# A change to a kernel

A Trainium2 kernel in raw Bass. Each change is traced through the code before it is run; then its result is given, and at the end why.

## The inputs

The reference program's inputs, by name, type and shape:

~~~text
x: float32 [3125, 256]
src: int32 [100000]
dst: int32 [100000]
node_type_24: int32 [3125]
L0_gnn_emb: float32 [24, 256]
L0_gnn_le_W1: float32 [1024, 512]
L0_gnn_le_b1: float32 [1024]
L0_gnn_ln_g: float32 [1024]
L0_gnn_ln_b: float32 [1024]
L0_gnn_le_W2: float32 [256, 1024]
L0_gnn_le_b2: float32 [256]
L0_gnn_W1: float32 [256, 256]
L0_gnn_al1: float32 [4, 64]
L0_gnn_ar1: float32 [4, 64]
L0_gnn_b1: float32 [256]
L0_gnn_W2: float32 [256, 256]
L0_gnn_al2: float32 [4, 64]
L0_gnn_ar2: float32 [4, 64]
L0_gnn_b2: float32 [256]
L0_ffn_gate_w: float32 [256, 8]
L0_ffn_gate_b: float32 [8]
L0_ffn_w1: float32 [8, 256, 1024]
L0_ffn_b1: float32 [8, 1024]
L0_ffn_w2: float32 [8, 1024, 256]
L0_ffn_b2: float32 [8, 256]
L1_gnn_W_w: float32 [256, 256]
L1_gnn_W_b: float32 [256]
L1_gnn_U_w: float32 [256, 256]
L1_gnn_U_b: float32 [256]
L1_gnn_V_w: float32 [256, 256]
L1_gnn_V_b: float32 [256]
L1_gnn_attn_l: float32 [256]
L1_gnn_attn_r: float32 [256]
L1_gnn_gamma: float32 [256]
L1_gnn_beta: float32 [256]
L1_ffn_W1: float32 [256, 1024]
L1_ffn_b1: float32 [1024]
L1_ffn_Wg: float32 [1024, 8]
L1_ffn_bg: float32 [8]
L1_ffn_Wd: float32 [8, 1024, 256]
L1_ffn_bd: float32 [8, 256]
~~~

## The kernel

This version passes the check below. Parts that the changes do not touch are left out, as marked.

~~~python
from contextlib import ExitStack
import numpy as np
import concourse.bass as bass
from concourse import mybir
F32 = mybir.dt.float32
BF16 = mybir.dt.bfloat16
I32 = mybir.dt.int32
U32 = mybir.dt.uint32
ALU = mybir.AluOpType
ACT = mybir.ActivationFunctionType
AX = mybir.AxisListType
ds = bass.ds
P = 128
N = 3125
D = 256
NB = -(-N // P)
NP = NB * P
TAIL = N - (NB - 1) * P
E = 100000
EC = -(-E // P)
ET = 4
# ... lines 22 to 34 left out
CAP = max(1, -(-5 * N // (4 * NE)))
CS = -(-CAP // P) * P
TP = P // 2
TF = CAP // P
LEFT = CAP - TF * P
QK = 3
NX = NE * CS // P
NT = -(-(N + NE * (TP - 1)) // P)
TW = D + H
SPREAD = 20.0
# ... lines 45 to 51 stand in the diff
NL = 4
CK = NB * CW
SPAN = [(0, 8), (2, 12), (6, 16), (8, 20)]
FULL = ET - 1
SPAN_AT = [NB * sum(hi - lo for lo, hi in SPAN[:j]) for j in range(ET)]
RW = SPAN_AT[FULL] + CK
CN = N + CW + 3
# ... lines 59 to 62 left out
NDC = -(-N // DC)
# ... lines 64 to 67 left out
QC = QR + QM
QB = -(-N // 32)
# ... lines 70 to 108 left out
def alloc(nc, ctx, stage=""):
    def sb(name, shape, dt=F32):
        return ctx.enter_context(nc.sbuf_tensor(stage + name, shape, dt))
    def ps(name, shape, dt=F32):
        return ctx.enter_context(nc.psum_tensor(stage + name, shape, dt))
# ... lines 114 to 120 left out
    def sem(name):
        sems.append(nc.alloc_semaphore(stage + name))
        return sems[-1]
    return sb, ps, sem
def ln_stats(nc, v, act_std, X, mv, st, rstd, s_st, s_var, s_std, eps):
    with v.Fori(0, NB) as b:
        nc.vector.bn_stats(st[:, ds(b * 6, 6)], X[:, ds(b * D, D)]).then_inc(s_st, 1)
# ... lines 128 to 141 left out
class Tables:
    def __init__(self, nc, C, A, sb, sem, p, room):
        self.nc, self.C, self.A, self.p = nc, C, A, p
# ... lines 145 to 165 left out
    def gpsimd(self):
        self.nc.gpsimd.iota(self.gidi[:, :], pattern=[[P, GC]], base=0, channel_multiplier=1).then_inc(self.s_gid, 1)
# ... lines 168 to 229 left out
def stage_sort(nc, C, A):
    with ExitStack() as ctx:
        sb, ps, sem = alloc(nc, ctx, "sort_")
# ... lines 233 to 236 left out
        cnt = sb("cnt", [P, NB]); base = sb("base", [P, NB]); tri = sb("tri", [P, P]); onesq = sb("onesq", [P, P])
# ... lines 238 to 241 left out
        s_pairs = sem("s_pairs"); s_e = sem("s_e"); s_tri = sem("s_tri"); s_cnt = sem("s_cnt"); s_base = sem("s_base"); s_v = sem("s_v")
        s_mine = sem("s_mine"); s_run = sem("s_run"); s_place = sem("s_place"); s_done = sem("s_done")
        s_cp = sem("s_cp"); s_sc = [sem(f"s_sc{k}") for k in range(2)]; s_go = sem("s_go"); s_n = sem("s_n"); s_d = sem("s_d"); s_first = sem("s_first")
        def if_unsorted(eng):
            return eng.If(eng.value_load(C.unsorted[0:1, 0:1], min_val=0, max_val=1) == 1)
        with nc.Block(no_gpsimd_drain=True) as block:
# ... lines 248 to 252 left out
            def _(gp):
                with if_unsorted(gp):
                    nc.gpsimd.iota(ei[:, :], pattern=[[1, EC]], base=0, channel_multiplier=EC).then_inc(s_e, 1)
# ... lines 256 to 260 left out
                    def scatter(c, k):
                        nc.gpsimd.tensor_copy(to[k][:, :], placei[:, ds(c, 1)]).then_inc(s_cp, 1)
                        nc.gpsimd.tensor_copy(pair[k][:, :], pairs[:, ds(c, 1), :].rearrange("p c t -> p (c t)")).then_inc(s_cp, 1)
# ... lines 264 to 275 left out
            def _(v):
                with if_unsorted(v):
                    nc.vector.memset(onesq[:, :], 1.0).then_inc(s_cnt, 1)
# ... lines 279 to 282 left out
                    nc.vector.tensor_tensor(cnt[:, :], below[:, 1:NB + 1], below[:, 0:NB], ALU.subtract).then_inc(s_cnt, 1)
# ... lines 284 to 296 left out
                    with v.Fori(0, NB) as b:
                        nc.vector.tensor_scalar(mine[:, :], blk[:, :], C.iota[:, ds(b, 1)], None, ALU.is_equal).then_inc(s_mine, 1)
# ... lines 299 to 301 left out
                        nc.vector.scalar_tensor_tensor(out=run[:, :], in0=run[:, :], scalar=base[:, ds(b, 1)], in1=mine[:, :],
# ... lines 303 to 308 left out
            def _(pe):
                with if_unsorted(pe):
                    pe.wait_ge(s_tri, 2)
                    pe.wait_ge(s_cnt, 2)
                    nc.tensor.matmul(p_base[:, 0:NB], tri[:, :], cnt[:, :], start=True, stop=True).then_inc(s_base, 1)
# ... lines 314 to 321 left out
            t = nc.tensor.matmul(p[:, m * 2 * H:(m + 1) * 2 * H], w_rows[:, kc, m * P:m * P + P], alr[:, kc, :], start=(kc == 0), stop=(kc == KC - 1))
    t.then_inc(s_done, 1)
def when_near(C, eng, want):
    return eng.If(eng.value_load(C.near[0:1, 0:1], min_val=0, max_val=1) == want)
def stage_encode_count(nc, C, A):
    with ExitStack() as ctx:
        sb, ps, sem = alloc(nc, ctx, "encode_")
# ... lines 329 to 335 stand in the diff
            sb, ps, sem = alloc(nc, early, "prep_")
            room = C.feat[:, :]
            srcs = room[:, 0:EC].bitcast(I32); dsts = room[:, EC:2 * EC].bitcast(I32); pairs = room[:, 2 * EC:4 * EC].bitcast(I32).rearrange("p (c t) -> p c t", t=2)
            falls = room[:, 4 * EC:5 * EC]; spare = room[:, 5 * EC:NB * H * HW]; st = srcs.bitcast(F32)
            prd = spare[0:CP, 0:2 * EG].bitcast(I32).rearrange("p (i e) -> p i e", i=2); ramp = spare[:, 2 * EG:2 * EG + CK].bitcast(I32); b1 = spare[0:1, 2 * EG + CK:2 * EG + CK + F]
            padpair = sb("padpair", [P, QC, 2], I32); following = sb("following", [P, 1], I32); labi = sb("labi", [NB, P], I32); labf = sb("labf", [NB, P])
            onesq = sb("onesq", [P, P]); iotai = sb("iotai", [P, P], I32); wrong = sb("wrong", [P, 1]); zcol = sb("zcol", [P, 1])
            prs = sb("prs", [CP, 2, EG], I32)
            hi = sb("hi", [CP, 2, EG], I32); d0 = sb("d0", [CP, 2]); rel = sb("rel", [CP, 2, EG]); low = sb("low", [CP, 2, EG]); key = sb("key", [CP, 2, EG])
            same = hi[:, :, 0:EG - RUN + 1].bitcast(F32); reach = sb("reach", [CP, 2, ET]); begins = sb("begins", [CP, 2, ET]); upper = sb("upper", [CP, ET]); lower = sb("lower", [CP, ET]); runs = sb("runs", [CP, 2]); bad = sb("bad", [CP, 1])
# ... lines 346 to 362 left out
            lastp = CG // 2 - 1
            lastn = E - (CG - 1) * EG
            even = CP // 16 * 16
            with nc.Block(no_gpsimd_drain=True) as block:
                @block.sync
                def _(sp):
                    by_group = [(A[name][0:CP * EG].rearrange("(p e) -> p e", e=EG), A[name][CP * EG:(CG - 1) * EG].rearrange("(p e) -> p e", e=EG)) for name in ("dst", "src")]
# ... lines 370 to 373 left out
                    for t, name, halves in ((prd, "dst", by_group[0]), (prs, "src", by_group[1])):
                        sp.dma_start(t[even:CP, 0, :], halves[0][even:CP, :]).then_inc(s_pr, 16)
                        sp.dma_start(t[even:lastp, 1, :], halves[1][even:lastp, :]).then_inc(s_pr, 16)
                        sp.dma_start(t[lastp:lastp + 1, 1, 0:lastn], A[name][(CG - 1) * EG:E].rearrange("(p e) -> p e", p=1)).then_inc(s_pr, 16)
# ... lines 378 to 401 left out
                def _(gp):
                    nc.gpsimd.memset(C.ident[:, :], 0.0).then_inc(s_pool, 1)
                    nc.gpsimd.iota(iotai[:, :], pattern=[[1, P]], base=0, channel_multiplier=0).then_inc(s_pool, 1)
# ... lines 405 to 407 left out
                    nc.gpsimd.iota(ramp, pattern=[[1, CK]], base=0, channel_multiplier=0).then_inc(s_pool, 1)
# ... lines 409 to 413 left out
                def _(v):
                    nc.vector.memset(prd[even:CP, :, :], -1).then_inc(s_z, 1)
                    nc.vector.memset(prs[even:CP, :, :], 0).then_inc(s_z, 1)
# ... lines 417 to 421 left out
                    nc.vector.memset(following[:, :], N).then_inc(s_ze, 1)
# ... lines 423 to 432 left out
                    nc.vector.tensor_copy(C.iota[:, :], iotai[:, :]).then_inc(s_c, 1)
                    nc.vector.tensor_scalar(C.bigi[:, :], C.ident[:, :], BIG, None, ALU.mult).then_inc(s_c, 1)
                    nc.vector.tensor_copy(C.identb[:, :], C.ident[:, :]).then_inc(s_c, 1)
                    nc.vector.tensor_copy(ramp16[:, :], ramp).then_inc(s_c, 1)
                    v.wait_ge(s_c, 1)
                    v.wait_ge(s_stk, 2)
                    nc.vector.tensor_copy(iotaS[:, :].rearrange("p (s n) -> p s n", n=QP)[:, :, 0:NC],
                                          C.iota[:, 0:NC].unsqueeze(1).broadcast_to([P, 3, NC])).then_inc(s_stk, 1)
# ... lines 441 to 457 left out
                    nc.vector.tensor_copy(d0i[:, :], p_m[0:1, 0:CG]).then_inc(s_v, 1)
                    v.wait_ge(s_turn, 1)
                    nc.vector.tensor_copy(keyT[:, :, :], p_k[:, :, 0:ET * CP]).then_inc(s_tab, 1)
# ... lines 461 to 463 left out
                    nc.vector.tensor_tensor(same, rel[:, :, 0:EG - RUN + 1], rel[:, :, RUN - 1:EG], ALU.is_equal).then_inc(s_bad, 1)
                    v.wait_ge(s_turn, 2)
                    nc.vector.tensor_copy(lowT[:, :, :], p_k[:, :, 0:ET * CP]).then_inc(s_tab, 1)
# ... lines 467 to 469 left out
                    nc.vector.tensor_tensor(begins[:, :, :], starts, lower[:, :].unsqueeze(1).broadcast_to([CP, 2, ET]), ALU.is_lt).then_inc(s_bad, 1)
# ... lines 471 to 474 left out
                    nc.vector.tensor_tensor(reach[:, :, :], reach[:, :, :], upper[:, :].unsqueeze(1).broadcast_to([CP, 2, ET]), ALU.is_ge).then_inc(s_bad, 1)
# ... lines 476 to 481 left out
                    nc.vector.tensor_tensor(reach[:, :, :], reach[:, :, :], runs[:, :].unsqueeze(2).broadcast_to([CP, 2, ET]), ALU.max).then_inc(s_bad, 1)
# ... lines 483 to 501 left out
                    nc.vector.tensor_scalar(ranked[:, :], C.unsorted[:, :], 0.0, None, ALU.is_equal).then_inc(s_g, 1)
                    v.wait_ge(s_g, 2)
                    nc.vector.scalar_tensor_tensor(out=C.dense_ok[:, :], in0=p_m[:, 0:1], scalar=0.0, in1=ranked[:, :], op0=ALU.is_equal, op1=ALU.mult).then_inc(s_g, 1)
# ... lines 505 to 508 left out
                def _(act):
                    act.wait_ge(s_zx, 2)
                    act.dma_start(labi[0:NB - 1, :], A["node_type_24"][0:(NB - 1) * P].rearrange("(b p) -> b p", p=P)).then_inc(s_lab, 16)
                    act.dma_start(labi[NB - 1:NB, 0:TAIL], A["node_type_24"][(NB - 1) * P:N].rearrange("(a p) -> a p", a=1)).then_inc(s_lab, 16)
                    act.dma_start(C.X[0:TAIL // 16 * 16, (NB - 1) * D:NB * D], A["x"][(NB - 1) * P:(NB - 1) * P + TAIL // 16 * 16, :]).then_inc(s_x, 16)
                    act.dma_start(C.X[TAIL // 16 * 16:TAIL, (NB - 1) * D:NB * D], A["x"][(NB - 1) * P + TAIL // 16 * 16:N, :]).then_inc(s_x, 16)
# ... lines 515 to 517 left out
                    flat = C.cnt[:, :, :].rearrange("p b d -> p (b d)").bitcast(F32)
                    cuts = [k * (words // 4) for k in range(4)] + [words]
                    for k in range(4):
                        nc.scalar.copy(flat[:, cuts[k]:cuts[k + 1]], zcol[:, 0:1].broadcast_to([P, cuts[k + 1] - cuts[k]])).then_inc(s_zero, 1)
                    act.wait_ge(s_lw, 2)
                    nc.scalar.copy(lab_w[:, :], p_u[0:ST, :, :].rearrange("p a f -> p (a f)")).then_inc(s_hi, 1)
                    for c in range(FC + 1):
                        if c == 1:
                            act.wait_ge(s_rest, 1)
                            nc.scalar.copy(lab_w[QP:2 * QP, :], part[QP:2 * QP, :]).then_inc(s_hi, 1)
                            nc.scalar.copy(lab_w[2 * QP:ST, :], part[2 * QP:ST, :]).then_inc(s_hi, 1)
                        act.wait_ge(s_p, c + 1)
                        o = w21[:, c, :] if c < FC else b21[:, :]
                        nc.scalar.copy(o, p_z[:, c % 2, 0:D + 2 * H]).then_inc(s_pc, 1)
                    ln_sqrt(nc, act, rstd, s_var, s_std)
                    act.wait_ge(s_rest, 2)
                    nc.scalar.copy(lab_w[2 * QP:ST, :], part[2 * QP:ST, :]).then_inc(s_hi, 1)
# ... lines 535 to 538 left out
                def _(pe):
                    pe.wait_ge(s_pool, 3)
                    pe.wait_ge(s_d0, 1)
                    for i in range(2):
                        t = nc.tensor.transpose(p_m[0:1, i * CP:(i + 1) * CP], d0[:, i:i + 1], C.ident[0:CP, 0:CP])
                    t.then_inc(s_d0T, 1)
                    for turn, (done, rows) in enumerate(((s_key, key), (s_low, low))):
# ... lines 546 to 550 left out
                        for i in range(2):
                            for j in range(ET):
                                t = nc.tensor.transpose(p_k[:, i, j * CP:(j + 1) * CP], rows[:, i, j * P:j * P + P], C.ident[0:CP, 0:CP])
# ... lines 554 to 565 left out
                    nc.tensor.matmul(p_m[:, 0:1], onesq[0:CP, :], bad[:, :], start=True, stop=True).then_inc(s_sum, 1)
# ... lines 567 to 569 left out
                    for c in range(FC + 1):
                        if c >= 2:
                            pe.wait_ge(s_pc, c - 1)
                        for kc in range(KC):
                            lhs = w2[:, kc, c * P:c * P + P] if c < FC else b2r[:, kc, :]
                            t = nc.tensor.matmul(p_z[:, c % 2, 0:D + 2 * H], lhs, wg[:, kc, :], start=(kc == 0), stop=(kc == KC - 1))
                        t.then_inc(s_p, 1)
# ... lines 577 to 598 stand in the diff
        def own(g, j):
            lo, hi = SPAN[j]
            at = SPAN_AT[j] + (lo * NB if j == FULL else 0)
            return R[g % NL][:, at:at + (hi - lo) * NB]
        def near_keys(j):
            return ramp16[:, SPAN[j][0] * NB:SPAN[j][1] * NB]
        def whole(g, j):
            return R[g % NL][:, SPAN_AT[j]:RW] if j == FULL else own(g, j)
        def to_count(g, j):
            lo, hi = (0, CW) if j == FULL else SPAN[j]
            return p_c[g % 2][:, lo * NB:hi * NB]
        def counted(g):
            return p_c[g % 2][:, 0:CK].rearrange("p (d b) -> p b d", b=NB)
        with nc.Block(no_gpsimd_drain=True) as block:
# ... lines 613 to 619 left out
            def _(gp):
                nc.gpsimd.tensor_scalar(back[:, :], C.iota[:, :], -1.0, None, ALU.mult).then_inc(s_back, 1)
                gp.wait_ge(s_back, 1)
                for g in range(CG):
                    if g % 3 == 0:
                        continue
                    i, p = divmod(g, CP)
                    if g >= NL:
                        gp.wait_ge(s_cnt, g - NL + 1)
                    for j in range(ET):
                        nc.gpsimd.tensor_scalar(L[g % NL][:, j, :], back[:, :], lowT[:, i, j * CP + p:j * CP + p + 1], None, ALU.is_equal).then_inc(s_Lp, 1)
            @block.vector
            def _(v):
                def one_hots(g):
# ... lines 634 to 648 stand in the diff
                        v.wait_ge(s_xT, b - 1)
                    nc.vector.tensor_scalar(oh[k][:, :], iotaS[:, :], C.lab[:, b:b + 1], None, ALU.is_equal).then_inc(s_own, 1)
                def moments(b):
                    for c in range(2):
                        v.wait_ge(s_u, b * 2 + c + 1)
                        nc.vector.bn_stats(st2[:, c, :], p_u[:, c, :]).then_inc(s_bn, 1)
                    v.wait_ge(s_bn, b * 3 + 2)
# ... lines 656 to 659 left out
                    nc.vector.tensor_scalar(sd2[:, :], mv2[:, 1:2], 1e-5, None, ALU.add).then_inc(s_var2, 1)
                def inverse(b):
                    v.wait_ge(s_sd, b + 1)
                    nc.vector.reciprocal(rs2[:, :], sd2[:, :]).then_inc(s_rs, 1)
                    v.wait_ge(s_rs, b + 1)
                    nc.vector.scalar_tensor_tensor(out=off2[:, :], in0=mv2[:, 0:1], scalar=-1.0, in1=rs2[:, :], op0=ALU.mult, op1=ALU.mult).then_inc(s_off2, 1)
                def features(b):
# ... lines 667 to 673 stand in the diff
                means = mv[:, :].rearrange("p (b t) -> p b t", t=2)[:, :, 0]
                nc.vector.scalar_tensor_tensor(out=off[:, :], in0=means, scalar=-1.0, in1=rstd[:, :], op0=ALU.mult, op1=ALU.mult).then_inc(s_off, 1)
                for b in range(3):
                    own_hot(b)
                for g in range(NL - 1):
                    one_hots(g)
                moments(0)
                inverse(0)
                for b in range(NB):
                    for j in range(per):
                        g = b * per + j
                        if g + NL - 1 < CG:
                            one_hots(g + NL - 1)
                        if g < CG:
# ... lines 688 to 690 left out
                                moments(b + 1)
                            if j == 5:
                                inverse(b + 1)
                        if j == 6:
                            features(b)
                        if j == 7 and b + 3 < NB:
# ... lines 697 to 715 stand in the diff
                    nc.scalar.activation(xn[b % 2][:, :], C.X[:, b * D:(b + 1) * D], ACT.Identity, bias=off[:, b:b + 1], scale=rstd[:, b:b + 1]).then_inc(s_xn, 1)
                def scaled(b, c):
                    if c == 0:
                        act.wait_ge(s_off2, b + 1)
                        if b >= 1:
                            act.wait_ge(s_zT, b * 2)
                    nc.scalar.activation(z[:, c * 512:c * 512 + 512], p_u[:, c, :], ACT.Identity, bias=off2[:, 0:1], scale=rs2[:, 0:1]).then_inc(s_z, 1)
                def copy_x(b):
# ... lines 724 to 726 left out
                    nc.scalar.copy(xT[b % 2][:, :], p_x[:, 0:KC * P]).then_inc(s_xTc, 1)
                    nc.scalar.copy(ohT[b % 2][:, :], p_x[0:ST, KC * P:KC * P + P]).then_inc(s_xTc, 1)
# ... lines 729 to 731 left out
                def affine(b, a):
                    if a == 0 and b >= 1:
                        act.wait_ge(s_f, b)
                    act.wait_ge(s_zT, b * 2 + a + 1)
                    for c in range(4 * a, 4 * a + 4):
                        nc.scalar.activation(zT[:, c, :], p_z[:, a, (c % 4) * P:(c % 4) * P + P], ACT.Relu, bias=bcol[:, c:c + 1], scale=gcol[:, c:c + 1]).then_inc(s_zTc, 1)
                act.wait_ge(s_w, 48)
                act.wait_ge(s_off, 1)
                normalise(0)
# ... lines 741 to 749 stand in the diff
                for b in range(NB):
                    for j in range(per):
                        g = b * per + j
                        if j == 0 and b + 1 < NB:
# ... lines 754 to 761 stand in the diff
                            scaled(b + 1, j - 5)
                        if j == 7 and b + 3 < NB:
                            normalise(b + 3)
            @block.tensor
            def _(pe):
                def count(g):
# ... lines 768 to 776 stand in the diff
                def turn_x(b):
                    k = b % 2
                    pe.wait_ge(s_xn, b + 1)
                    pe.wait_ge(s_own, b + 1)
                    if b >= 1:
                        pe.wait_ge(s_xTc, b * 2)
                    for c in range(KC):
# ... lines 784 to 831 left out
def stage_scores(nc, C, layer):
    with ExitStack() as ctx:
        sb, ps, sem = alloc(nc, ctx, f"scores{layer}_")
# ... lines 835 to 842 left out
        with nc.Block(no_gpsimd_drain=True) as block:
# ... lines 844 to 856 left out
            def _(v):
# ... lines 858 to 882 left out
                nc.vector.tensor_tensor(C.near[:, :], fits[:, :], C.dense_ok[:, :], ALU.mult).then_inc(s_v, 1)
# ... lines 884 to 886 left out
            def _(act):
                act.wait_ge(s_y, 1)
                nc.scalar.activation(rise[:, :], y[:, :, :].rearrange("p b h -> p (b h)"), ACT.Exp, scale=1.0 - SLOPE).then_inc(s_rise, 1)
                act.wait_ge(s_dd, 1)
                nc.scalar.activation(feat[:, :, HD], dd[:, :, :].rearrange("p b h -> p (b h)"), ACT.Exp).then_inc(s_e, 1)
                nc.scalar.activation(C.steep[:, :], dd[:, :, :].rearrange("p b h -> p (b h)"), ACT.Exp, scale=SLOPE - 1.0).then_inc(s_e, 1)
                act.wait_ge(s_rT, 1)
                nc.scalar.copy(riseT[:, :], p_r[0:NB * H, 0:P]).then_inc(s_rc, 1)
# ... lines 895 to 902 left out
def stage_attend_dense(nc, C, layer):
    with ExitStack() as ctx:
        sb, ps, sem = alloc(nc, ctx, f"dense{layer}_")
# ... lines 906 to 913 left out
        full, last = N // DC, N % DC
# ... lines 915 to 917 left out
        def width(c):
            return min(DC, N - c * DC)
        def blocks(c):
            return -(-width(c) // P)
        with nc.Block(no_gpsimd_drain=True) as block:
# ... lines 923 to 931 left out
            def _(v):
                with when_near(C, v, 1):
                    nc.vector.memset(C.acc[:, (NB - 1) * H * HW:NB * H * HW], 0.0).then_inc(s_pad, 1)
                    for c in range(full):
# ... lines 936 to 938 left out
                        for q in range(NB):
# ... lines 940 to 942 left out
                            for h in range(H):
                                out, rise = W[t % 3][:, h, 0:n].rearrange("p (b d) -> p b d", d=P), B[c % 2][:, 0:blocks(c), h, :]
                                count = C.cnt[:, q, c * DC:c * DC + n].rearrange("p (b d) -> p b d", d=P)
# ... lines 946 to 952 left out
                    for h in range(H):
# ... lines 954 to 958 left out
                        nc.vector.tensor_tensor(ends[h], ends[h], C.cnt[:, :, full * DC:N], ALU.mult).then_inc(s_end, 1)
            @block.scalar
            def _(act):
                with when_near(C, act, 1):
                    def take(c):
# ... lines 964 to 967 left out
                        for a in range(NQ):
                            nc.scalar.copy(part[:, a, 0:n], p_o[c % 2][:, a, 0:n]).then_inc(s_part, 1)
                    def keep(c):
                        for b in range(blocks(c)):
# ... lines 972 to 975 left out
                            for a in range(NQ):
                                lo, hi = a * MT, min(HW, (a + 1) * MT)
                                nc.scalar.copy(to[:, :, lo:hi], p_r[u % 2][0:rows, a, :].rearrange("p (h d) -> p h d", h=H)[:, :, MT - (hi - lo):MT]).then_inc(s_acc, 1)
# ... lines 979 to 983 left out
                    nc.scalar.copy(C.acc[0:last, (NB - 1) * H * HW:NB * H * HW], p_o[0][0:last, 0, 0:H * HW]).then_inc(s_rest, 1)
# ... lines 985 to 1021 left out
def stage_attend(nc, C, A, table, layer):
    with ExitStack() as ctx:
        sb, ps, sem = alloc(nc, ctx, f"attend{layer}_")
# ... lines 1025 to 1043 left out
        s_dl = sem("s_dl"); s_oh = sem("s_oh"); s_T = sem("s_T"); s_cp = sem("s_cp"); s_bc = sem("s_bc")
# ... lines 1045 to 1050 left out
        with nc.Block(no_gpsimd_drain=True) as block:
            @block.sync
            def _(sp):
                with when_near(C, sp, 0):
                    tables.sync(sp)
                    def load(g, k, i):
                        off = sp.value_load(C.gofs[0:1, ds(g, 1)], min_val=0, max_val=E)
                        sp.dma_start(ix[k][:, :, :].rearrange("p c t -> p (c t)"),
                                     C.edges[ds(off, EG), :].rearrange("(p c) t -> p (c t)", c=ET)).then_inc(s_ix[k], 16)
# ... lines 1060 to 1081 left out
            def _(v):
                with when_near(C, v, 0):
# ... lines 1084 to 1096 left out
                    def one_hot(g, k):
                        v.wait_ge(s_ix[k], i_of(g, k) + 16)
                        nc.vector.tensor_scalar(dl[k % 2][:, :], ix[k][:, :, 1], C.gbase[:, ds(g, 1)], None, ALU.subtract).then_inc(s_dl, 1)
                        v.wait_ge(s_dl, g + 1)
                        nc.vector.tensor_tensor(oh[k % 2][:, :, :], C.iota[:, :].unsqueeze(1).broadcast_to([P, ET, P]),
                                                dl[k % 2][:, :].unsqueeze(2).broadcast_to([P, ET, P]), ALU.is_equal).then_inc(s_oh, 1)
# ... lines 1103 to 1106 left out
                    def new_max(g, k, blk):
                        mxb = mx[:, ds(blk * H, H)]
                        erb = C.em[:, ds(blk * 2 * H, H)]
                        mb = C.em[:, ds(blk * 2 * H + H, H)]
# ... lines 1111 to 1136 left out
                    def accumulate(g, k, blk):
                        a = C.acc[:, ds(blk * HD4, HD4)]
# ... lines 1139 to 1144 left out
                    def block_of(g):
                        return v.value_load(C.gblk[0:1, ds(g, 1)], min_val=0, max_val=NB - 1)
# ... lines 1147 to 1167 left out
            def _(act):
                with when_near(C, act, 0):
                    def front(g, k):
                        act.wait_ge(s_T, g + 1)
                        nc.scalar.copy(ohT[k % 2][:, :], p_oT[:, :]).then_inc(s_cp, 1)
                        nc.scalar.copy(elT[k % 2][:, :], p_eT[0:H, :]).then_inc(s_cp, 1)
                        nc.scalar.activation(pen[k % 2][:, :], p_oT[:, :], ACT.Copy, bias=-1.0).then_inc(s_cp, 1)
# ... lines 1175 to 1190 left out
            def _(pe):
                with when_near(C, pe, 0):
                    tables.tensor(pe)
                    pe.wait_ge(s_sel, 2)
                    def transposes(g, k):
                        pe.wait_ge(s_oh, g + 1)
# ... lines 1197 to 1210 left out
                    def expand(g, k, blk):
                        pe.wait_ge(s_em, g + 1)
                        for j in range(ET):
                            t = nc.tensor.matmul(p_ex[:, j, :], ohT[k % 2][:, j * P:j * P + P], C.em[:, ds(blk * 2 * H, 2 * H)], start=True, stop=True)
# ... lines 1215 to 1221 left out
                    def step(g, k, last=False):
                        expand(g, k, pe.value_load(C.gblk[0:1, ds(g, 1)], min_val=0, max_val=NB - 1))
# ... lines 1224 to 1239 left out
def stage_between(nc, C, A):
    with ExitStack() as ctx:
        sb, ps, sem = alloc(nc, ctx, "between_")
# ... lines 1243 to 1252 left out
        with nc.Block(no_gpsimd_drain=True) as block:
# ... lines 1254 to 1288 left out
            def _(act):
                act.wait_ge(s_w, 64)
                for b in range(NB):
# ... lines 1292 to 1294 left out
                    for c in range(KC):
                        nc.scalar.activation(hT[b % 2][:, c * P:c * P + P], p_t[b % 2][:, c * P:c * P + P], ACT.Relu, bias=cols[:, c:c + 1]).then_inc(s_tc, 1)
# ... lines 1297 to 1319 left out
def stage_route(nc, C, A):
    with ExitStack() as ctx:
        sb, ps, sem = alloc(nc, ctx, "route_")
        bias = sb("bias2", [P, D]); den = sb("den2", [P, NB * H])
# ... lines 1324 to 1330 left out
        one = sb("one", [P, NB, NE], BF16); up = sb("up", [P, P]); upb = sb("upb", [P, P], BF16); onesq = sb("onesq2", [P, P], BF16)
# ... lines 1332 to 1339 left out
        s_xa = sem("s_xa"); s_t = sem("s_t"); s_tc = sem("s_tc"); s_l = sem("s_l"); s_lc = sem("s_lc"); s_one = sem("s_one"); s_cs = sem("s_cs")
        s_ex0 = sem("s_ex0"); s_ex1 = sem("s_ex1"); s_lane = sem("s_lane"); s_mark = sem("s_mark"); s_in = sem("s_in"); s_tab = sem("s_tab"); s_out = sem("s_out"); s_xad = sem("s_xad"); s_nil = sem("s_nil"); s_low = sem("s_low"); s_part = sem("s_part"); s_sum = sem("s_sum")
        s_fill = sem("s_fill"); s_next = sem("s_next")
        with nc.Block(no_gpsimd_drain=True) as block:
            @block.sync
            def _(sp):
                sp.dma_start(bias[:, :], A["b2"].partition_broadcast(P)).then_inc(s_w, 16)
# ... lines 1347 to 1366 left out
            def _(gp):
                nc.gpsimd.memset(C.edst[:, :], -1).then_inc(s_fill, 1)
                nc.gpsimd.memset(up[:, :], 1.0).then_inc(s_pl, 1)
                nc.gpsimd.iota(vali[:, :], pattern=[[P, NB]], base=0, channel_multiplier=1).then_inc(s_pl, 1)
# ... lines 1371 to 1379 left out
            def _(v):
# ... lines 1381 to 1388 left out
                nc.vector.tensor_scalar(val[:, :], vali[:, :], float(N), None, ALU.is_lt).then_inc(s_v, 1)
                nc.vector.tensor_copy(lo[:, :], vali[:, 0:1]).then_inc(s_nil, 1)
                nc.vector.memset(nil[:, :], 0.0).then_inc(s_nil, 1)
                nc.vector.tensor_scalar(hi[:, :], C.iota[:, 0:NB], float(-NB), None, ALU.add).then_inc(s_nil, 1)
# ... lines 1393 to 1398 left out
                def shifted(b):
                    v.wait_ge(s_e1, b + 1)
                    nc.vector.tensor_tensor(t1[b % 2][:, :], t1[b % 2][:, :], bias[:, :], ALU.add).then_inc(s_e2, 1)
# ... lines 1402 to 1442 left out
                nc.vector.tensor_scalar(ahead[:, :], C.iota[:, 0:NE], float(-NE), None, ALU.add).then_inc(s_top, 1)
                v.wait_ge(s_top, 2)
                nc.vector.tensor_tensor(ex[:, :, :], lg[:, :, :], top[:, :].unsqueeze(2).broadcast_to([P, NB, NE]), ALU.subtract).then_inc(s_ex0, 1)
                nc.vector.tensor_tensor(cand[:, :, :], lg[:, :, :], top[:, :].unsqueeze(2).broadcast_to([P, NB, NE]), ALU.is_equal).then_inc(s_top, 1)
# ... lines 1447 to 1453 left out
                nc.vector.tensor_tensor(one[:, :, :], C.iota[:, 0:NE].unsqueeze(1).broadcast_to([P, NB, NE]),
                                        ixf[:, :].unsqueeze(2).broadcast_to([P, NB, NE]), ALU.is_equal).then_inc(s_v, 1)
                v.wait_ge(s_v, 6)
                nc.vector.tensor_tensor(one[:, :, :], one[:, :, :], val[:, :].unsqueeze(2).broadcast_to([P, NB, NE]), ALU.mult).then_inc(s_one, 1)
# ... lines 1458 to 1471 left out
                nc.vector.tensor_tensor(pos3[:, :, :], pos3[:, :, :], one[:, :, :], ALU.mult).then_inc(s_v, 1)
# ... lines 1473 to 1491 left out
                nc.vector.tensor_tensor(intile[:, :, :], C.iota[:, 0:NX].unsqueeze(1).broadcast_to([P, NB, NX]),
                                        tile[:, :].unsqueeze(2).broadcast_to([P, NB, NX]), ALU.is_equal).then_inc(s_lane, 1)
# ... lines 1494 to 1508 left out
                for b in range(0, NB, 5):
                    nc.vector.tensor_tensor(inlane[:, b:b + 5, :], C.iota[:, 0:P].unsqueeze(1).broadcast_to([P, 5, P]),
                                            lane[:, b:b + 5].unsqueeze(2).broadcast_to([P, 5, P]), ALU.is_equal).then_inc(s_in, 1)
# ... lines 1512 to 1524 left out
            def _(act):
                for b in range(NB + 1):
# ... lines 1527 to 1529 left out
                    if b >= 1:
# ... lines 1531 to 1533 left out
                        nc.scalar.copy(xT[(b - 1) % 2][:, :], p_t[(b - 1) % 2][:, 0:KC * P]).then_inc(s_tc, 1)
# ... lines 1535 to 1538 left out
                nc.scalar.activation(marks[:, :, 1, :], intile[:, :, :], ACT.Copy, scale=lo[:, 0:1]).then_inc(s_low, 1)
            @block.tensor
            def _(pe):
# ... lines 1542 to 1559 left out
                pe.wait_ge(s_one, 1)
                o = one[:, :, :].rearrange("p b e -> p (b e)")
# ... lines 1562 to 1574 left out
def stage_experts(nc, C, A):
    with ExitStack() as ctx:
        sb, ps, sem = alloc(nc, ctx, "experts_")
# ... lines 1578 to 1597 left out
        s_base = sem("s_base"); s_q = sem("s_q"); s_cnt = sem("s_cnt"); s_b = sem("s_b"); s_tot = sem("s_tot")
        s_edge0 = sem("s_edge0"); s_ix = sem("s_ix"); s_ixg = sem("s_ixg"); s_dl = sem("s_dl"); s_m = sem("s_m"); s_where = sem("s_where"); s_mixed = sem("s_mixed"); s_b3 = sem("s_b3"); s_bs = sem("s_bs")
        b3 = sb("b3", [1, 3 * D]); b3m = sb("b3m", [1, 3 * D], BF16)
        def load_quarter(eng, q, s_ix):
            off = eng.value_load(edge0i[0:1, q:q + 1], min_val=0, max_val=E)
            eng.dma_start(C.ixq[:, q, :, :].rearrange("p c t -> p (c t)"),
                          C.edges[ds(off, P * QR), :].rearrange("(p c) t -> p (c t)", c=QR)).then_inc(s_ix, 16)
        with nc.Block(no_gpsimd_drain=True) as block:
# ... lines 1606 to 1631 left out
            def _(gp):
                nc.gpsimd.iota(basei[:, :], pattern=[[P // H, QN]], base=0, channel_multiplier=0).then_inc(s_base, 1)
                nc.gpsimd.iota(sloti[:, :], pattern=[[0, 1]], base=0, channel_multiplier=1).then_inc(s_base, 1)
                def load_x(e):
# ... lines 1636 to 1638 left out
                    for t in range(TS):
                        n = e * CS // P + t
                        gp.indirect_dma_start(out=xi[k][:, t, :], out_offset=None, in_=C.xa_d[:, :],
                                              in_offset=bass.IndirectOffsetOnAxis(ap=C.ewhere[:, n:n + 1], axis=0), bounds_check=N - 1, oob_is_err=False).then_inc(s_x[k], 16)
# ... lines 1643 to 1668 left out
            def _(v):
                nc.vector.memset(onesq[:, :], 1.0).then_inc(s_q, 1)
                def boundaries():
# ... lines 1672 to 1676 left out
                    nc.vector.tensor_scalar(relb[:, :], C.iota[:, 0:QN + 1], q0[:, 0:1], None, ALU.subtract).then_inc(s_b, 1)
                    v.wait_ge(s_b, 3)
                    for k in range(QK + 2):
                        if k >= 2:
                            v.wait_ge(s_cnt, k - 1)
                        nc.vector.tensor_scalar(junk[k % 2][:, :], rel[:, :], float(k), 0.0, ALU.is_ge, ALU.add, accum_out=nk[:, k:k + 1]).then_inc(s_cnt, 1)
                    v.wait_ge(s_cnt, QK + 2)
# ... lines 1684 to 1696 left out
                    nc.vector.tensor_scalar(ranked[:, :], C.unsorted[:, :], 0.0, None, ALU.is_equal).then_inc(s_q, 1)
                    v.wait_ge(s_q, 4)
                def starts():
                    v.wait_ge(s_tot, 1)
                    nc.vector.tensor_scalar(edge0[:, :], p_q[:, 0:QN + 1], -1.0, float(E), ALU.mult, ALU.add).then_inc(s_q, 1)
                    nc.vector.scalar_tensor_tensor(out=ok[:, :], in0=p_q[:, QN + 1:QN + 2], scalar=0.0, in1=ranked[:, :], op0=ALU.is_equal, op1=ALU.mult).then_inc(s_q, 1)
# ... lines 1703 to 1761 left out
                def shared(p, bias, share, out, w):
                    done, n = tiles[0] + 1, 6 * tiles[0]
                    tiles[0] += 1
                    nc.vector.tensor_tensor(y[0:w, :], p, bias, ALU.add).then_inc(s_yc, 1)
# ... lines 1766 to 1769 left out
                    nc.vector.tensor_scalar(fin[0:w, :], y[0:w, :], 0.0, 0.0, ALU.mult, ALU.is_equal).then_inc(s_guard, 1)
                    nc.vector.tensor_tensor(real[0:w, :], y[0:w, :], y[0:w, :], ALU.is_equal).then_inc(s_guard, 1)
# ... lines 1772 to 1797 left out
            def _(act):
                for e in range(NE):
                    act.wait_ge(s_t, e + 1)
                    nc.scalar.copy(xT[:, :, :], p_t[:, :, 0:CAP]).then_inc(s_tc, 1)
                    for c in range(FC):
                        act.wait_ge(s_h, e * FC + c + 1)
                        nc.scalar.activation(hT[:, c, :], p_h[:, c % 2, 0:CAP], ACT.Relu, bias=b1[:, e, c:c + 1]).then_inc(s_hc, 1)
# ... lines 1805 to 1850 left out
def stage_gated_in(nc, C, A):
    with ExitStack() as ctx:
        sb, ps, sem = alloc(nc, ctx, "gated_in_")
        w3 = sb("w3", [P, KC, 3 * D]); al = sb("al", [P, D]); ar = sb("ar", [P, D]); onesS = sb("onesSg", [ST, P], BF16)
        yb = [sb(f"yb{k}", [P, D]) for k in range(4)]
        st = sb("st", [P, NB * 6]); mv = sb("mv", [P, NB * 2]); rstd = sb("rstd", [P, NB]); off = sb("off", [P, NB]); s_off = sem("s_off")
# ... lines 1857 to 1864 left out
        s_one = sem("s_one"); s_xn = sem("s_xn"); s_t = sem("s_t"); s_tc = sem("s_tc"); s_a = sem("s_a"); s_row = sem("s_row"); s_x = sem("s_x")
# ... lines 1866 to 1868 left out
        with nc.Block(no_gpsimd_drain=True) as block:
            @block.sync
            def _(sp):
# ... lines 1872 to 1878 left out
                def back(b, k):
                    sp.wait_ge(s_row, b * 3 + 1)
                    sp.wait_ge(s_pass, b * 2 + 2)
                    sp.dma_start(C.tab3[ds(b * P, P), :], row[k][:, :]).then_inc(s_rowd[k], 16)
# ... lines 1883 to 2034 left out
def stage_strips(nc, C, A):
    with ExitStack() as ctx:
        sb, ps, sem = alloc(nc, ctx, "strips_")
# ... lines 2038 to 2083 left out
        def each_step(group, tail):
# ... lines 2085 to 2090 left out
            last, one, two = NB - 1, QC, 2 * QC
# ... lines 2092 to 2390 left out
        sb, ps, sem = alloc(nc, ctx, "gated_")
        C.acc3 = C.Wd[:, 0:NB * 2 * D]; C.wr3 = sb("wr3", [P, NB * 3 * D], BF16)
        C.ix = sb("ixall", [P, NG * ET, 2], I32); C.dl = sb("dlall", [P, NG * ET])
# ... lines 2394 to 2561 left out
        sb, ps, sem = alloc(nc, ctx, "gate_")
# ... lines 2563 to 2743 left out
def stage_dense(nc, C, A, out):
    with ExitStack() as ctx:
        sb, ps, sem = alloc(nc, ctx, "dense_")
# ... lines 2747 to 2750 left out
        one = sb("one", [P, NB, NE], BF16); tot = sb("tot", [P, NB, NE]); run = sb("run", [P, NE, NB]); pos3 = sb("pos3", [P, NB, NE])
# ... lines 2752 to 2985 left out
def build(nc, A, out):
    C = Consts()
    C.edge_rows = P * EC + P * QC
    def dram(name, shape, dt=F32):
        return nc.dram_tensor(name, shape, dt, kind="Internal").ap()
    C.edges = dram("edges_d", (C.edge_rows, 2), I32)
    C.gtab_d = dram("gtab_d", (2, GC * P), I32)
    C.tab1 = dram("tab1_d", (NP, TW))
    C.tab2 = dram("tab2_d", (NP, TW))
    C.tab3 = dram("tab3_d", (NP, 2 * D))
    C.rise_d = dram("rise_d", (NB * H, P))
    C.u_d = dram("u_d", (NP, D))
    C.wr_d = dram("wr_d", (3, NP, D), BF16)
    C.hx_d = dram("hx_d", (NP, F + D))
    C.dlr_d = dram("dlr_d", (NB * QC * H, P), BF16)
    C.agg_d = dram("agg_d", (NP, 2 * D))
    C.xa_d = dram("xa_d", (NP, D))
    C.ffn_out = dram("ffn_out_d", (NE * CAP, D))
    with ExitStack() as ctx:
        sb, ps, sem = alloc(nc, ctx)
        C.X = sb("X", [P, NB * D])
        C.ident = sb("ident", [P, P]); C.bigi = sb("bigi", [P, P], BF16); C.identb = sb("identb", [P, P], BF16); C.iota = sb("iota", [P, P]); C.lab = sb("lab", [P, NB])
        C.gofs = sb("gofs", [1, GC * P], I32); C.gblk = sb("gblk_r", [1, GC * P], I32)
        C.gblkb = sb("gblkb", [P, GC * P], I32); C.gbase = sb("gbase", [P, GC * P])
        C.kept = sb("kept", [P, NB]); C.back = sb("back", [P, NB], I32)
        C.unsorted = sb("unsorted", [P, 1], I32); C.even = sb("even", [P, 1], I32)
        with ExitStack() as first:
# ... lines 3013 to 3016 left out
            C.near = sb("near", [P, 1], I32); C.dense_ok = sb("dense_ok", [P, 1])
            C.feat = sb("feat", [P, NB * H * HW])
            counts = ExitStack()
            C.cnt = counts.enter_context(nc.sbuf_tensor("cnt", [P, NB, CN], U8, side="right"))
# ... lines 3021 to 3037 left out
            bias = ExitStack()
            C.b3S = bias.enter_context(nc.sbuf_tensor("b3S", [ST, 3 * D], BF16, side="right"))
            ahead = ExitStack()
            def early(name, shape, dt=F32):
                return ahead.enter_context(nc.sbuf_tensor(name, shape, dt, side="right"))
# ... lines 3043 to 3046 left out
        sb, ps, sem = alloc(nc, ctx)
        C.lg = sb("lg", [P, NB, NE]); C.hrow = sb("hrow", [P, F]); C.s_rows = sem("s_rows")
# ... lines 3049 to 3096 left out
~~~

## The check

Each version is built for the chip and then run in the instruction-level simulator with its race detector on. The run must end, and the outputs must be finite and agree with the reference within bounds. A version can fail by a data race, a semaphore race, a deadlock, NaN or inf, wrong values, a read of memory that it has not written, or a refusal by the build. The simulator fills memory that was never written with NaN and refuses most reads of bytes that still belong to an earlier tile.

## Change 1, to the kernel above

~~~diff
--- before.py
+++ after.py
@@ -45,7 +45,7 @@
 DM = D + 2
 GW = D + 1
 U8 = mybir.dt.uint8
-U16 = mybir.dt.uint16
+F16 = mybir.dt.float16
 CG = -(-E // EG)
 CP = CG // 2
 CW = 20
@@ -329,7 +329,7 @@
         w1 = sb("w1", [P, KC, F]); w21 = sb("w21", [P, FC, D + 2 * H]); b21 = sb("b21", [P, D + 2 * H]); lab_w = sb("lab_w", [ST, F], BF16)
         gcol = sb("gcol", [P, FC]); bcol = sb("bcol", [P, FC]); iotaS = sb("iotaS", [P, ST])
         mv = sb("mv", [P, NB * 2]); rstd = sb("rstd", [P, NB])
-        d0i = sb("d0i", [1, CG], I32); keyT = sb("keyT", [P, 2, ET * CP]); lowT = sb("lowT", [P, 2, ET * CP]); ramp16 = sb("ramp16", [P, CK], U16)
+        d0i = sb("d0i", [1, CG], I32); keyT = sb("keyT", [P, 2, ET * CP]); lowT = sb("lowT", [P, 2, ET * CP]); ramp16 = sb("ramp16", [P, CK], F16)
         s_w = sem("s_w")
         words = NB * CN // 4
         with ExitStack() as early:
@@ -577,22 +577,21 @@
                     pe.wait_ge(s_d, 4)
                     nc.tensor.matmul(p_m[:, 256:257], onesq[:, :], wrong[:, :], start=True, stop=True).then_inc(s_sum, 1)
         sb, ps, sem = alloc(nc, ctx, "mix_")
-        one = sb("one", [P, 1])
         xn = [sb(f"xn{k}", [P, D]) for k in range(2)]
         oh = [sb(f"ohl{k}", [P, ST]) for k in range(2)]
         xT = [sb(f"xT{k}", [P, KC * P]) for k in range(2)]
         ohT = [sb(f"ohlT{k}", [ST, P], BF16) for k in range(2)]
         st2 = sb("st2", [P, 2, 6]); mv2 = sb("mv2", [P, 2]); sd2 = sb("sd2", [P, 1]); rs2 = sb("rs2", [P, 1]); off2 = sb("off2", [P, 1]); off = sb("off", [P, NB])
         z = sb("z", [P, F]); zT = sb("zT", [P, FC, P]); back = sb("back", [P, P])
-        L = [sb(f"L{k}", [P, ET, P], BF16) for k in range(NL)]; away = [sb(f"away{k}", [P, ET, P], BF16) for k in range(2)]
+        L = [sb(f"L{k}", [P, ET, P], BF16) for k in range(NL)]; iob = sb("iob", [P, P], BF16); edge = [sb(f"edge{k}", [P, NB]) for k in range(4)]
         R = [sb(f"R{k}", [P, RW], BF16) for k in range(NL)]
         p_x = ps("p_x", [P, 512]); p_u = ps("p_u", [P, 2, 512]); p_z = ps("p_z", [P, 2, 512]); p_f = ps("p_f", [P, 512])
         p_c = [ps(f"p_c{k}", [P, 512]) for k in range(2)]
-        s_clear = sem("s_clear"); s_one = sem("s_one"); s_off = sem("s_off"); s_own = sem("s_own"); s_off2 = sem("s_off2")
+        s_clear = sem("s_clear"); s_off = sem("s_off"); s_own = sem("s_own"); s_off2 = sem("s_off2")
         s_xn = sem("s_xn"); s_xT = sem("s_xT"); s_xTc = sem("s_xTc"); s_u = sem("s_u"); s_bn = sem("s_bn"); s_var2 = sem("s_var2")
         s_sd = sem("s_sd"); s_rs = sem("s_rs"); s_z = sem("s_z"); s_zT = sem("s_zT"); s_zTc = sem("s_zTc")
         s_f = sem("s_f"); s_row = sem("s_row"); s_rowd = sem("s_rowd")
-        s_oh = sem("s_oh"); s_cnt = sem("s_cnt"); s_add = sem("s_add"); s_away = sem("s_away"); s_L = sem("s_L"); s_back = sem("s_back"); s_Lp = sem("s_Lp")
+        s_oh = sem("s_oh"); s_cnt = sem("s_cnt"); s_add = sem("s_add"); s_away = sem("s_away"); s_put = sem("s_put"); s_edge = sem("s_edge"); s_L = sem("s_L"); s_back = sem("s_back"); s_iob = sem("s_iob"); s_Lp = sem("s_Lp")
         feat = C.feat[:, :].rearrange("p (b h d) -> p b h d", h=H, d=HW)
         per = -(-CG // NB)
         order = [FULL] + list(range(FULL))
@@ -634,15 +633,19 @@
                     i, p = divmod(g, CP)
                     if g >= NL:
                         v.wait_ge(s_cnt, g - NL + 1)
+                    if g % 3 == 0:
+                        for j in range(ET):
+                            nc.vector.tensor_scalar(L[g % NL][:, j, :], iob[:, :], lowT[:, i, j * CP + p:j * CP + p + 1], None, ALU.is_equal).then_inc(s_L, 1)
                     for j in order:
                         nc.vector.tensor_scalar(own(g, j), near_keys(j), keyT[:, i, j * CP + p:j * CP + p + 1], None, ALU.is_equal).then_inc(s_oh, 1)
                 def add(g):
                     at = v.value_load(d0i[0:1, g:g + 1], min_val=0, max_val=N - 1)
-                    a = C.cnt[:, :, ds(at, CW)]
-                    v.wait_ge(s_cnt, g + 1)
+                    a = C.cnt[:, :, ds(at, 1)].rearrange("p b d -> p (b d)")
+                    v.wait_ge(s_edge, g + 1)
                     if g > 0:
                         v.wait_ge(s_add, g)
-                    nc.vector.tensor_tensor(a, a, counted(g), ALU.add).then_inc(s_add, 1)
+                        v.wait_ge(s_put, g)
+                    nc.vector.tensor_tensor(a, a, edge[g % 4][:, :], ALU.add).then_inc(s_add, 1)
                 def own_hot(b):
                     k = b % 2
                     if b >= 2:
@@ -667,7 +670,8 @@
                     v.wait_ge(s_f, b + 1)
                     nc.vector.tensor_tensor(feat[:, b, :, 0:HD], p_f[:, 0:D].rearrange("p (h d) -> p h d", h=H), b21[:, 0:D].rearrange("p (h d) -> p h d", h=H), ALU.add).then_inc(s_row, 1)
                     nc.vector.tensor_tensor(C.ler[:, b * 2 * H:(b + 1) * 2 * H], p_f[:, D:D + 2 * H], b21[:, D:D + 2 * H], ALU.add).then_inc(s_row, 1)
-                nc.vector.memset(one[:, :], 1.0).then_inc(s_one, 1)
+                nc.vector.tensor_scalar(iob[:, :], C.iota[:, :], -1.0, None, ALU.mult).then_inc(s_iob, 1)
+                v.wait_ge(s_iob, 1)
                 for k in range(NL):
                     nc.vector.memset(R[k][:, SPAN_AT[FULL]:RW], 0.0).then_inc(s_clear, 1)
                 v.wait_ge(s_clear, NL)
@@ -697,19 +701,15 @@
                             own_hot(b + 3)
             @block.scalar
             def _(act):
-                def near(g):
-                    if g % 3:
-                        return
-                    i, p = divmod(g, CP)
-                    k = g // 3 % 2
-                    if g >= 6:
-                        act.wait_ge(s_L, g // 3 - 1)
-                    for j in range(ET):
-                        nc.scalar.activation(away[k][:, j, :], C.iota[:, :], ACT.Abs, bias=lowT[:, i, j * CP + p:j * CP + p + 1]).then_inc(s_away, 1)
-                    act.wait_ge(s_away, (g // 3 + 1) * ET)
-                    if g >= NL:
-                        act.wait_ge(s_cnt, g - NL + 1)
-                    nc.scalar.activation(L[g % NL][:, :, :], away[k][:, :, :], ACT.Relu, bias=one[:, 0:1], scale=-1.0).then_inc(s_L, 1)
+                def put(g):
+                    at = act.value_load(d0i[0:1, g:g + 1], min_val=0, max_val=N - 1)
+                    act.wait_ge(s_cnt, g + 1)
+                    if g > 0:
+                        act.wait_ge(s_put, g)
+                    if g >= 4:
+                        act.wait_ge(s_add, g - 3)
+                    nc.scalar.copy(edge[g % 4][:, :], counted(g)[:, :, 0]).then_inc(s_edge, 1)
+                    nc.scalar.copy(C.cnt[:, :, ds(at + 1, CW - 1)], counted(g)[:, :, 1:CW]).then_inc(s_put, 1)
                 def normalise(b):
                     if b >= 2:
                         act.wait_ge(s_xT, b - 1)
@@ -741,9 +741,6 @@
                 normalise(1)
                 copy_x(0)
                 normalise(2)
-                act.wait_ge(s_one, 1)
-                for g in range(NL - 1):
-                    near(g)
                 root(0)
                 scaled(0, 0)
                 scaled(0, 1)
@@ -754,8 +751,8 @@
                             copy_x(b + 1)
                         if j < 2:
                             affine(b, j)
-                        if g + NL - 1 < CG:
-                            near(g + NL - 1)
+                        if g < CG:
+                            put(g)
                         if j == 4 and b + 1 < NB:
                             root(b + 1)
                         if j in (5, 6) and b + 1 < NB:
@@ -768,9 +765,10 @@
                     if g >= CG:
                         return
                     pe.wait_ge(s_oh, (g + 1) * ET)
-                    pe.wait_ge(s_Lp if g % 3 else s_L, (g - g // 3) * ET if g % 3 else g // 3 + 1)
+                    pe.wait_ge(s_Lp if g % 3 else s_L, (g - g // 3) * ET if g % 3 else (g // 3 + 1) * ET)
                     if g >= 2:
-                        pe.wait_ge(s_add, g - 1)
+                        pe.wait_ge(s_edge, g - 1)
+                        pe.wait_ge(s_put, g - 1)
                     for j in order:
                         t = nc.tensor.matmul(to_count(g, j), L[g % NL][:, j, :], whole(g, j), start=(j == FULL), stop=(j == order[-1]))
                     t.then_inc(s_cnt, 1)
~~~

### Trace

1. Hunks in order.
- `U16` becomes `F16`.
- `ramp16` changes dtype and keeps shape [P, CK].
- `one` and the two `away` tiles go. `iob` [P,P] BF16 and four `edge` tiles [P,NB] arrive.
- Semaphores `s_put`, `s_edge`, `s_iob` are added and `s_one` is dropped.
- DVE `one_hots` builds L for g % 3 == 0.
- `add` touches one column of `C.cnt`.
- ACT `near` is replaced by `put`, which copies PSUM to `edge` and to 19 columns of `C.cnt`.
- The ACT prologue loses its `near` calls.
- PE `count` waits change for `s_L`, `s_edge` and `s_put`.

2. Sizes. NB = 25, CW = 20, CK = 500. With ET*P = 512 edges in a group, CG = 196, CP = 98 and per = 8, so 25*8 = 200 slots cover 196 groups. SBUF: `away` gave back 2*4*128*2 = 2048 bytes per partition; `iob` takes 256 and `edge` 400. Space shrinks.

3. `ramp16` in fp16. Is every value exact? The ramp runs 0..499 and fp16 is exact to 2048. The only writer is DVE `tensor_copy(ramp16[:, :], ramp)`, a converting copy. The reader is an fp32 compare. Closed. No printed line still names `U16`, `one` of this stage, or `away`.

4. L for g % 3 == 0. `iob` = -iota, 0..-127, exact in bf16. It is completed before use by `v.wait_ge(s_iob, 1)`. Is the sign right? The old code computed relu(1 - |iota + lowT|), which is one where -iota equals lowT. The GpSimd branch compares `back` = -iota with the same scalar. The values are equal. `lowT` was written in the previous block by DVE.

5. L slot reuse. g = 6 writes L[2], last read by count(2); `one_hots(6)` waits s_cnt >= 3, meaning counts 0..2 are complete. g = 3 is the first use of L[3] and needs no wait. GpSimd writes only other g. PE wait for g = 0: s_L >= 4; g = 3: 8; g = 195: 66*4 = 264. DVE issues four increments per such g, 66 groups. The counts match, and DVE is the only producer.

6. PSUM `p_c[g % 2]`. ACT reads it twice in `put(g)`, after `act.wait_ge(s_cnt, g + 1)`. PE count(g) overwrites it after s_edge >= g-1 and s_put >= g-1: for g = 2 both are 1, so both reads of group 0 have completed; for g = 100, both 99. DVE no longer reads the bank. count(g+1) writes the other bank. No collision.

7. `edge` ring. put(4) writes edge[0] after s_add >= 1, so add(0) has finished reading. put(195): s_add >= 192, add(191), the same slot 3. DVE reads after s_edge >= g+1, and ACT increments it once for each g. Closed.

8. Arithmetic of overwrite against accumulate. Edges sorted by dst: let group g start at a and g+1 at a', with every dst of g <= a'. Group g leaves zeros past its last dst. Column a' may hold a contribution of g, and add(g+1) adds to it. Columns a'+1..a'+19 hold zero so far, so a copy equals an addition. With a' = a the same holds. When a' is beyond a+19, column a' still holds the earlier block's zero fill. The values are right for sorted edges.

9. Ordering on `C.cnt`. add(g+1) touches a', possibly written by put(g): `v.wait_ge(s_put, g)`, one lower for index g+1, gives s_put >= g+1, so put(g) is complete. put(g+1) writes a'+1 and up and waits s_put >= g+1 against put(g). Can put(g+1) overlap an unfinished add(g) at column a? As a <= a', a lies below a'+1: disjoint bytes. add(g) and put(g) are disjoint too. This rests on sorted starts. Unsorted starts would let put(g+1) cover column a with only s_add >= g-2 known. Whether the check feeds unsorted edges is not printed; the dense counts are used only when `dense_ok` allows it.

10. Bounds. at <= 3124, the last column written is 3124+19 = 3143, and CN = 3148. Inside. `d0i` comes from the earlier block, so the ACT register load is behind its end. DVE and ACT may write uint8 to SBUF; the 4-byte rule is for PSUM writes.

11. Shapes. `counted(g)` is [P, 25, 20]; `[:, :, 0]` is [P, 25], matching `edge`; `[:, :, 1:CW]` is [P, 25, 19], matching the destination. `ds(at, 1)` followed by a merge of (b d) has strides (3148, 1) with an inner count of 1: mathematically it is one dim of step 3148. The result is legal if the builder merges a unit dim, which the printed lines do not settle.

12. Deadlock. DVE add(g) waits for ACT put(g), which waits for count(g), whose one-hots were issued at slot g-3, and for puts up to g-1. put(g) waits s_add g-3, an earlier slot. At j = 5 ACT issues put(g) before scaled(b+1), which needs DVE inverse(b+1) after add(g): no cycle. features(b) at j = 6 needs affine(b, 0..1), issued at j = 0, 1. At j = 0 ACT runs copy_x and affine before put(g), so PE must reach those transposes without needing put(g). count(g) and count(g+1) do not need it; only a lead of two slots would. The PE loop is left out, and no printed line shows such a lead.

13. Removed waits. The old `near` waits guarded `away` and L only; both guards went with their buffers or moved to DVE.

14. Forecast. The riskiest access is the ACT copy into `C.cnt[:, :, ds(at + 1, CW - 1)]` beside the DVE add. It closes by disjoint columns for sorted edges and by `v.wait_ge(s_put, g)`. The remaining risks are the unit-dim merge, the unseen PE order, and unsorted inputs. A pass is expected.

Verdict before the run: it passes the check (chance of passing: 77 in 100).

### Result

The version passed the check.

## Why change 1 passed

A near version failed with a data race:

~~~text
PsumBankConflict: PSUM bank conflict (core 0): DVE READ(mix_p_c0) and the earlier Activation READ(mix_p_c0) both use PSUM bank 6, partitions 0-31, and nothing orders them: the earlier instruction is Activation instruction #38 and engine DVE is only synchronized with Activation instructions through #30.
Prior Instruction I-5785 : ACT TensorCopy out=[dt.uint8@cnt_set:R[Activation_tmp_5786][[78700, 128], [3148, 25], [1, 19]]] in=[dt.float32@mix_p_c0_set+25:[[512, 128], [1, 25], [25, 19]]]  update:S[mix_s_put]++1
[cut]
~~~

From that version to this one (the hunks that bear on the fault; one other is left out):

~~~diff
--- before.py
+++ after.py
@@ -584,5 +584,5 @@
         st2 = sb("st2", [P, 2, 6]); mv2 = sb("mv2", [P, 2]); sd2 = sb("sd2", [P, 1]); rs2 = sb("rs2", [P, 1]); off2 = sb("off2", [P, 1]); off = sb("off", [P, NB])
         z = sb("z", [P, F]); zT = sb("zT", [P, FC, P]); back = sb("back", [P, P])
-        L = [sb(f"L{k}", [P, ET, P], BF16) for k in range(NL)]; iob = sb("iob", [P, P], BF16)
+        L = [sb(f"L{k}", [P, ET, P], BF16) for k in range(NL)]; iob = sb("iob", [P, P], BF16); edge = [sb(f"edge{k}", [P, NB]) for k in range(4)]
         R = [sb(f"R{k}", [P, RW], BF16) for k in range(NL)]
         p_x = ps("p_x", [P, 512]); p_u = ps("p_u", [P, 2, 512]); p_z = ps("p_z", [P, 2, 512]); p_f = ps("p_f", [P, 512])
@@ -642,9 +642,9 @@
                     at = v.value_load(d0i[0:1, g:g + 1], min_val=0, max_val=N - 1)
                     a = C.cnt[:, :, ds(at, 1)].rearrange("p b d -> p (b d)")
-                    v.wait_ge(s_cnt, g + 1)
+                    v.wait_ge(s_edge, g + 1)
                     if g > 0:
                         v.wait_ge(s_add, g)
                         v.wait_ge(s_put, g)
-                    nc.vector.tensor_tensor(a, a, counted(g)[:, :, 0], ALU.add).then_inc(s_add, 1)
+                    nc.vector.tensor_tensor(a, a, edge[g % 4][:, :], ALU.add).then_inc(s_add, 1)
                 def own_hot(b):
                     k = b % 2
@@ -707,4 +707,7 @@
                     if g > 0:
                         act.wait_ge(s_put, g)
+                    if g >= 4:
+                        act.wait_ge(s_add, g - 3)
+                    nc.scalar.copy(edge[g % 4][:, :], counted(g)[:, :, 0]).then_inc(s_edge, 1)
                     nc.scalar.copy(C.cnt[:, :, ds(at + 1, CW - 1)], counted(g)[:, :, 1:CW]).then_inc(s_put, 1)
                 def normalise(b):
@@ -765,5 +768,5 @@
                     pe.wait_ge(s_Lp if g % 3 else s_L, (g - g // 3) * ET if g % 3 else (g // 3 + 1) * ET)
                     if g >= 2:
-                        pe.wait_ge(s_add, g - 1)
+                        pe.wait_ge(s_edge, g - 1)
                         pe.wait_ge(s_put, g - 1)
                     for j in order:
~~~

The easiest place to break is the first column of each counted group. Both engines need `p_c[g % 2]`, and both were released by the same matmul. In the near version `add(g)` waited on `v.wait_ge(s_cnt, g + 1)` and read `counted(g)[:, :, 0]` from PSUM, while `put(g)` waited for the same count and read `counted(g)[:, :, 1:CW]`. `v.wait_ge(s_put, g)` covered only the copies of earlier groups.

The message shows this: a DVE read and the earlier Activation copy I-5785, updating `mix_s_put`, both on `mix_p_c0`, bank 6, unordered. The pair is likely `put(g)` and `add(g)` of one group. The different columns do not help. The rule comes from the message and from the Trainium skill's PSUM page: two engines must not use one bank and quadrant together, even when both only read.

Here ACT alone reads the bank. It copies column 0 into `edge[g % 4]`, and DVE waits on `v.wait_ge(s_edge, g + 1)` and reads SBUF. The ring is protected by `act.wait_ge(s_add, g - 3)`. PE refills the bank after `pe.wait_ge(s_edge, g - 1)` and `pe.wait_ge(s_put, g - 1)`, so both ACT reads have finished.

The trace in hindsight. The forecast was right. Step 6 decided it: ACT is the only reader of the bank, and PE waits for both of its reads. Step 7 closed the ring that makes this possible; 192 adds do cover add(191), slot 3. Step 14 ranked the `C.cnt` overlap as riskiest, whereas the near run broke on the PSUM reads.



Steps 2 and 12 use left-out lines (the value of `EG`, the PE loop, the place of the `add(g)` call before `inverse`), and steps 8 and 9 assume sorted edges. The result settles that the build accepts the unit-dim merge of step 11 and that the PE order of step 12 does not hang in the simulator. Unsorted starts remain open: no run shows whether such input was tried. The chip: not run.

To carry over. When a PSUM result is split between two engines, check that their accesses to the same bank and quadrant are ordered, reads and disjoint columns included. If one engine copies a part to SBUF for the other, check the ready wait, the ring-reuse wait and the PE refill wait.
